# A change to a kernel

A Trainium2 kernel in raw Bass for eight cores. Each change is traced through the code before it is run; then its result is given, and at the end why.

## The inputs

From the reference program:

~~~python
kernel_name = 'mk_cond_resid_d2_seqx_r8_51d876'
~~~

The reference program's inputs, by name, type and shape, before any split over the cores:

~~~text
x: float32 [8, 128, 256]
cond_2048: float32 [8, 256]
L0_cond_Wq: float32 [128, 128]
L0_cond_Wo: float32 [128, 128]
L1_cond_ada_w: float32 [256, 1536]
L1_cond_ada_b: float32 [1536]
L1_cond_qkv_w: float32 [256, 6144]
L1_cond_qkv_b: float32 [6144]
L1_cond_out_w: float32 [2048, 256]
L1_cond_out_b: float32 [256]
L1_cond_ffn_w1: float32 [256, 1024]
L1_cond_ffn_b1: float32 [1024]
L1_cond_ffn_w2: float32 [1024, 256]
L1_cond_ffn_b2: float32 [256]
~~~

## The kernel

This version passes the check below. Parts that the changes do not touch are left out, as marked.

~~~python
from contextlib import ExitStack
import concourse.bass as bass
from concourse import mybir
F32 = mybir.dt.float32
F32R = mybir.dt.float32r
ALU = mybir.AluOpType
ACT = mybir.ActivationFunctionType
AX = mybir.AxisListType
P = 128
CORES = 8
T = 256
D = 128
NH0, DK = 8, 16
NH1, DH = 16, 128
DIM, INNER, MLP = T, NH1 * DH, 4 * T
KT = DIM // P
NEG = 1e30
LN_EPS = 1e-6
HEAD_ROWS = 32
MASK_ROW = DK
MAX_ROW = DK + 1
TILES = 2
TILE_HEADS = NH0 // TILES
HALF_SCALE1 = float(DH) ** -0.25
ROW = 32
ROWS = P // ROW
PAIRS = NH1 // 2
HPG = 4
GROUPS = NH1 // HPG
MB = MLP // P
AT = 4
V_STEPS = (0, 3, 5)
SPLIT_MB = MB - 2
FIRST_BUSY, LN_BUSY = 6, (4, 3)
X_IN, W_REP, ROLES = 0, T, T + TILES * P
FRONT = ROLES + 3
MASK, TEMB, ADA_B, QKV_B, B1 = 0, T, T + 2, T + 14, T + 62
TABLE = T + 70
def row_roles():
    import numpy as np
    t = np.zeros((P, 3), np.float32)
    for j in range(TILE_HEADS):
        o = j * HEAD_ROWS
        t[o:o + DK, 0] = DK ** -0.5
        t[o + MASK_ROW] = NEG, -NEG, 1.0
        t[o + MAX_ROW, 1] = 1.0
    return t
def build_program(nc, front, table, rows, wo_t, ada_w, w_qk, w_v, w_out, w_1, w_2, out):
    ctx = ExitStack()
    with ctx:
        def sb(name, shape, dt=F32):
            return ctx.enter_context(nc.sbuf_tensor(name, shape, dt))
        semaphores = {}
        def s(name):
            if name not in semaphores:
                semaphores[name] = ctx.enter_context(nc.semaphore("s_" + name))
            return semaphores[name]
# ... lines 58 to 67 left out
        ident = sb("ident", [P, P])
        ada = sb("ada", [P, 3, KT, 2 * DIM])
        temb_wide = sb("temb_wide", [P, KT, ROW])
        mod_rows = sb("mod_rows", [P, 2, P])
        gate_rows = sb("gate_rows", [P, 2, P])
        mod = sb("mod", [P, 8])
# ... lines 74 to 77 left out
        moments = sb("moments", [P, 2, 2])
        deviation = sb("deviation", [P, 2])
        rstd = sb("rstd", [P, 2])
# ... lines 81 to 83 left out
        left = sb("left", [P, TILES, T])
        right = sb("right", [P, TILES, T])
        left_max = sb("left_max", [P, TILES, T])
        max_cols = sb("max_cols", [P, TILES, 2, P])
# ... lines 88 to 92 left out
        w1 = exp0[:, 0:4, :, :].rearrange("p h k t -> p (h k t)").rearrange("p (k n) -> p k n", k=KT)
        w2 = exp0[:, 4:8, :, :].rearrange("p h k t -> p (h k t)").rearrange("p (m n) -> p m n", m=MB)
        wqk = sb("wqk", [P, PAIRS, KT, 4, DH])
# ... lines 96 to 105 left out
        x2 = sb("x2", [P, DIM])
        warm = sb("warm", [P, 4])
        xn = sb("xn", [P, DIM])
        x1 = sb("x1", [P, KT, D])
        x2_t = sb("x2_t", [P, KT, D])
        result = sb("result", [P, DIM])
        prob = sb("prob", [P, 2, 2, D])
        prob_t = sb("prob_t", [P, 2, 2 * D])
        at = sb("at", [P, AT, 2, D])
        x_gate = sb("x_gate", [P, DIM])
        x_base = sb("x_base", [P, DIM])
        hidden = sb("hidden", [P, MB, D])
        hidden_h = sb("hidden_h", [P, MB, D], F32R)
        hidden_l = sb("hidden_l", [P, MB, D], F32R)
        banks = [ctx.enter_context(nc.psum_tensor(f"bank{i}", [P, 512], F32)) for i in range(8)]
        bank_z, bank_values, bank_warm = banks[4:6], banks[6], banks[7]
        bank_sums, bank_context, bank_out0 = (banks[0], banks[4]), (banks[1], banks[5]), banks[6]
        bank_rows, bank_mod, bank_gates = (banks[0], banks[3], banks[0]), (banks[1], banks[5]), [banks[i] for i in (3, 4, 5, 7)]
        bank_x1 = banks[4:6]
        bank_qk = banks[0:2]
        bank_v = banks[2]
        bank_s = banks[3:5]
        bank_t, bank_o = (banks[5], banks[0]), banks[7]
        bank_a = [banks[6]] * (PAIRS - 2) + [banks[1], banks[2]]
        bank_x2 = banks[3:5]
        bank_h = [banks[i] for i in (0, 1, 2, 5)]
        bank_f = banks[6]
        def three(pe, dst, ah, al, bh, bl, start, stop):
            pe.matmul(dst, al, bh, start=start, stop=False)
            pe.matmul(dst, ah, bl, start=False, stop=False)
            return pe.matmul(dst, ah, bh, start=False, stop=stop)
        def ln_moments(dve, l, src, ready, count):
            dve.wait_ge(ready, count)
            dve.bn_stats(stats[:, l, :], src).then_inc(s(f"ln_sums{l}"), 1)
            dve.wait_ge(s(f"ln_sums{l}"), 1)
            dve.bn_aggr(moments[:, l, :], stats[:, l, :]).then_inc(s(f"ln_moments{l}"), 1)
        def ln_deviation(act, l):
            if l == 0:
                act.wait_ge(s("epsilon"), 1)
            act.wait_ge(s(f"ln_moments{l}"), 1)
            act.activation(deviation[:, l:l + 1], moments[:, l, 1:2], ACT.Sqrt, bias=epsilon[:, :]).then_inc(s(f"ln_deviation{l}"), 1)
        def ln_normal(dve, l, src):
            dve.wait_ge(s(f"ln_deviation{l}"), 1)
            dve.reciprocal(rstd[:, l:l + 1], deviation[:, l:l + 1]).then_inc(s(f"ln_rstd{l}"), 1)
            dve.wait_ge(s(f"ln_rstd{l}"), 1)
            dve.tensor_scalar(xn[:, :], src, moments[:, l, 0:1], rstd[:, l:l + 1],
                              ALU.subtract, ALU.mult).then_inc(s(f"ln_normal{l}"), 1)
        def ln_turn(pe, l, bank):
            pe.wait_ge(s(f"ln_normal{l}"), 1)
            for k in range(KT):
                pe.transpose(bank[k][:, 0:P], xn[:, k * P:(k + 1) * P], ident[:, :]).then_inc(s(f"ln_turned{l}"), 1)
        def ln_modulate_act(act, l, bank, dst):
            act.wait_ge(s("modulation"), l + 1)
            act.wait_ge(s(f"ln_turned{l}"), 1)
            act.activation(dst[:, 0, :], bank[0][:, 0:P], ACT.Identity, bias=mod[:, 4 * l:4 * l + 1],
                           scale=mod[:, 4 * l + 2:4 * l + 3]).then_inc(s(f"ln_modulated{l}"), 1)
        def ln_modulate_dve(dve, l, bank, dst):
            dve.wait_ge(s("modulation"), l + 1)
            dve.wait_ge(s(f"ln_turned{l}"), 2)
            dve.tensor_scalar(dst[:, 1, :], bank[1][:, 0:P], mod[:, 4 * l + 3:4 * l + 4], mod[:, 4 * l + 1:4 * l + 2],
                              ALU.mult, ALU.add).then_inc(s(f"ln_modulated{l}"), 1)
        blk = ctx.enter_context(nc.Block())
        @blk.sync
        def _(sp):
            def load_ada(part):
                sp.dma_start(ada[:, part, :, :].rearrange("p k n -> p (k n)"), ada_w[part]).then_inc(s(f"ld_ada{part}"), 16)
            def load_qk(p):
                sp.dma_start(wqk[:, p, :, :, :].rearrange("p k w n -> p (k w n)"), w_qk[p])\
                  .then_inc(s(f"ld_qk{p}"), 16)
            def load_chunk(what, g):
                dst = (wv if what == "v" else wo)[:, g, :, :].rearrange("p a n -> p (a n)")
                sp.dma_start(dst, (w_v if what == "v" else w_out)[g]).then_inc(s(f"ld_{what}{g}"), 16)
            sp.dma_start(head[:, :], front).then_inc(s("ld_front"), 16)
            sp.dma_start(tab[:, :], table).then_inc(s("ld_table"), 16)
            sp.wait_ge(s("ld_front"), 16)
            load_ada(0)
            sp.dma_start(w_o[:, :, :, :], wo_t).then_inc(s("ld_w_o"), 16)
            load_qk(0)
            load_ada(1)
            load_qk(1)
            load_chunk("v", 0)
            sp.dma_start(row_b[:, :, :].rearrange("p a n -> p (a n)"), rows).then_inc(s("ld_rows"), 16)
            load_chunk("o", 0)
            load_qk(2)
            load_chunk("v", 1)
            load_qk(3)
            load_chunk("o", 1)
            load_qk(4)
            load_chunk("v", 2)
            load_ada(2)
            sp.wait_ge(s("weighed"), 2)
            sp.wait_ge(s("qk_biased"), 2)
            sp.dma_start(w2.rearrange("p m n -> p (m n)"), w_2).then_inc(s("ld_w2"), 16)
            sp.wait_ge(s("qk_biased"), 3)
            load_qk(5)
            load_chunk("o", 2)
            sp.wait_ge(s("qk_biased"), 4)
            load_qk(6)
            load_chunk("v", 3)
            sp.wait_ge(s("qk_biased"), 5)
            load_qk(7)
            load_chunk("o", 3)
            sp.wait_ge(s("qk_biased"), 6)
            sp.dma_start(w1.rearrange("p k n -> p (k n)"), w_1).then_inc(s("ld_w1"), 16)
            sp.wait_ge(s("result"), 1)
            sp.dma_start(out, result[:, :]).then_inc(s("stored"), 16)
            sp.wait_ge(s("stored"), 16)
        @blk.gpsimd
        def _(pool):
            pool.memset(ident[:, :], 0.0).then_inc(s("zeroed"), 1)
            pool.memset(ones_c[:, :, :], 0.0).then_inc(s("zeroed"), 1)
            pool.wait_ge(s("zeroed"), 2)
            pool.affine_select(out=ident[:, :], in_=ident[:, :], compare_op=ALU.not_equal, fill=1.0, base=0,
                               pattern=[[-1, P]], channel_multiplier=1).then_inc(s("constants"), 1)
            for a in range(2):
                pool.memset(ones_c[:, a, 16 * a:16 * a + 16], 1.0).then_inc(s("constants"), 1)
            pool.memset(max_cols[:, :, :, :], 0.0).then_inc(s("max_columns_zeroed"), 1)
            pool.memset(v_cols[:, :, :, :, :], 0.0).then_inc(s("value_columns_zeroed"), 1)
            pool.memset(epsilon[:, :], LN_EPS).then_inc(s("epsilon"), 1)
            pool.wait_ge(s("ld_table"), 16)
            for l in range(2):
                last = pool.tensor_scalar(mod_b[:, 4 * l:4 * l + 4], tab[:, ADA_B + 6 * l:ADA_B + 6 * l + 4], 1.0, 0.0,
                                          ALU.mult, ALU.add)
            last.then_inc(s("mod_b_copied"), 1)
            pool.wait_ge(s("mod_b_copied"), 1)
            scales = mod_b[:, :].rearrange("p (l i) -> p l i", l=2)[:, :, 2:4]
            pool.tensor_scalar(scales, scales, 1.0, None, ALU.add).then_inc(s("mod_b"), 1)
            pool.tensor_scalar(temb_wide[:, :, :], temb[:, :].unsqueeze(2).to_broadcast([P, KT, ROW]), 1.0, None, ALU.mult)\
                .then_inc(s("temb_wide"), 1)
            pool.tensor_scalar(qk_b[:, :].rearrange("p (h w) -> p w h", w=2),
                               qkv_b[:, 0:2 * NH1].rearrange("p (w h) -> p w h", w=2), HALF_SCALE1, None, ALU.mult)                .then_inc(s("qk_bias"), 1)
            pool.wait_ge(s("ln_modulated0"), KT)
            pool.wait_ge(s("rows_read"), 2)
            pool.tensor_tensor(gate_rows[:, 1, :], gate_rows[:, 0, :], row_b[:, 1, :], ALU.mult).then_inc(s("gate_bias_rows"), 1)
            pool.wait_ge(s("gates"), ROWS)
            for g in range(GROUPS):
                pool.wait_ge(s(f"ld_o{g}"), 16)
                pool.tensor_tensor(wo[:, g, :, :], wo[:, g, :, :],
                                   gate_bc[:, 0, :].unsqueeze(1).to_broadcast([P, HPG, DIM]), ALU.mult)\
                    .then_inc(s("weights_gated"), 1)
            for i in range(SPLIT_MB // 2):
                two = slice(2 * i, 2 * i + 2)
                pool.wait_ge(s("w2_gated"), i + 1)
                pool.tensor_scalar(w2_h[:, two, :], w2[:, two, :], 1.0, 0.0, ALU.mult, ALU.add).then_inc(s("w2_high"), 1)
                pool.wait_ge(s("w2_high"), i + 1)
                pool.tensor_tensor(w2_l[:, two, :], w2[:, two, :], w2_h[:, two, :].bitcast(F32), ALU.subtract)\
                    .then_inc(s("w2_split"), 1)
            pool.wait_ge(s("ln_modulated1"), KT)
            pool.tensor_tensor(x_base[:, :], x_base[:, :], x2[:, :], ALU.add).then_inc(s("x_base"), 1)
        @blk.tensor
        def _(pe):
            def keep_busy(n, bank):
                for _ in range(n):
                    pe.matmul(bank[:, 0:P], ones, ones, start=True, stop=True)
            def queries(g):
                if g == 0:
                    pe.wait_ge(s("ld_front"), 16)
                pe.matmul(bank_z[g][:, 0:T], w_rep[:, g, :], x_in[:, :], start=True, stop=True).then_inc(s("queries"), 1)
            def values():
                for k in range(2):
                    mm = pe.matmul(bank_values[:, k * P:(k + 1) * P], x_in[:, k * P:(k + 1) * P], w_q,
                                   start=True, stop=True)
                mm.then_inc(s("values"), 1)
            def scores_qk(g):
                pe.wait_ge(s("right"), g + 1)
                for k in range(2):
                    for j in range(TILE_HEADS):
                        o = HEAD_ROWS * j
                        if g == 1 and k == 0 and j == 2:
                            pe.wait_ge(s("value_columns"), 1)
                        mm = pe.matmul(banks[TILE_HEADS * g + j][:, k * T:(k + 1) * T],
                                       left[o:o + MAX_ROW, g, k * P:(k + 1) * P], right[o:o + MAX_ROW, g, :],
                                       start=True, stop=True)
                        if k == 1:
                            mm.then_inc(s("scores_q"), 1)
            def max_rows(g):
                pe.wait_ge(s("row_max"), TILE_HEADS * (g + 1))
                if g == 0:
                    pe.wait_ge(s("constants"), 3)
                for k in range(2):
                    mm = pe.transpose(banks[TILE_HEADS * g][:, k * P:(k + 1) * P], max_cols[:, g, k, :], ident[:, :])
                mm.then_inc(s("max_rows"), 1)
            def scores_kq(g):
                pe.wait_ge(s("left_with_max"), g + 1)
                for k in range(2):
                    for j in range(TILE_HEADS):
                        o = HEAD_ROWS * j
                        mm = pe.matmul(banks[TILE_HEADS * g + j][:, k * T:(k + 1) * T],
                                       right[o:o + MAX_ROW + 1, g, k * P:(k + 1) * P],
                                       left_max[o:o + MAX_ROW + 1, g, :], start=True, stop=True)
                        if k == 1:
                            mm.then_inc(s("scores_k"), 1)
            def rows_of(part, last=True):
                if part == 0:
                    pe.wait_ge(s("temb_wide"), 1)
                pe.wait_ge(s(f"ld_ada{part}"), 16)
                for k in range(KT):
                    for j in range(ROWS):
                        mm = pe.matmul(bank_rows[part][ROW * j:ROW * (j + 1), 0:P], temb_wide[:, k, :],
                                       ada[:, part, k, j * P:(j + 1) * P], start=(k == 0), stop=(last and k == KT - 1))
                if last:
                    mm.then_inc(s("rows"), 1)
            def gate_rows_of():
                rows_of(1, last=False)
                pe.wait_ge(s("ld_rows"), 16)
                for j in range(ROWS):
                    mm = pe.matmul(bank_rows[1][ROW * j:ROW * (j + 1), 0:P], ones[ROW * j:ROW * j + 1, 0:ROW],
                                   row_b[ROW * j:ROW * j + 1, 0, :], start=False, stop=True)
                mm.then_inc(s("rows"), 1)
            def turn_modulation(l):
                pe.wait_ge(s("rows_read"), 1 if l == 0 else 3)
                pe.transpose(bank_mod[l][:, 0:P], mod_rows[:, l, :], ident[:, :]).then_inc(s("modulation_turned"), 1)
            def spread():
                pe.wait_ge(s("rows_read"), 2)
                pe.wait_ge(s("gate_bias_rows"), 1)
                for a in range(2):
                    for j in range(ROWS):
                        mm = pe.matmul(bank_gates[j][:, a * P:(a + 1) * P], ones[ROW * j:ROW * j + 1, :],
                                       gate_rows[ROW * j:ROW * j + 1, a, :], start=True, stop=True)
                mm.then_inc(s("spread"), 1)
            def weigh(bank, a, k, columns):
                for half in range(2):
                    for j in range(4):
                        h = 4 * a + j
                        mm = pe.matmul(bank[32 * j:32 * j + 32, 0:P], columns(k, h, half),
                                       exp0[:, h, k, half * P:(half + 1) * P],
                                       start=(k == 0 and half == 0), stop=(k == 1 and half == 1))
                return mm
            def sums(a):
                pe.wait_ge(s("exps"), TILE_HEADS * (a + 1))
                for k in range(2):
                    mm = weigh(bank_sums[a], a, k, lambda k, h, half: ones_c[:, half, :])
                mm.then_inc(s("summed"), 1)
            def context(a):
                for k in range(2):
                    mm = weigh(bank_context[a], a, k, lambda k, h, half: v_cols[:, k, h, half, :])
                mm.then_inc(s("weighed"), 1)
            def add_input():
                pe.wait_ge(s("exps"), NH0 - 1)
                pe.matmul(bank_out0[:, 0:T], ident[:, :], x_in[:, :], start=True, stop=False)
            def project(a):
                pe.wait_ge(s("normalised"), a + 1)
                if a == 0:
                    pe.wait_ge(s("ld_w_o"), 16)
                for half in range(2):
                    mm = pe.matmul(bank_out0[:, half * P:(half + 1) * P], w_o[:, a, half, :], context0[:, a, :],
                                   start=False, stop=(a == 1 and half == 1))
                mm.then_inc(s("projected"), 1)
            def busy_after(h, bank):
                pe.wait_ge(s("row_max"), h)
                keep_busy(2, bank)
            keep_busy(FIRST_BUSY, bank_warm)
            for g in range(TILES):
                queries(g)
            values()
            keep_busy(1, bank_warm)
            scores_qk(0)
            scores_qk(1)
            for h in range(TILE_HEADS - 1):
                busy_after(h + 1, banks[h])
            max_rows(0)
            keep_busy(2, banks[1])
            scores_kq(0)
            for h in range(TILE_HEADS + 1, NH0 - 1):
                busy_after(h + 1, banks[h])
            max_rows(1)
            keep_busy(2, banks[5])
            scores_kq(1)
            sums(0)
            context(0)
            add_input()
            sums(1)
            context(1)
            project(0)
            project(1)
            rows_of(0)
            gate_rows_of()
            turn_modulation(0)
            keep_busy(2, bank_warm)
            ln_turn(pe, 0, bank_x1)
            keep_busy(2, bank_warm)
            def project_qk(p):
                pe.wait_ge(s(f"ld_qk{p}"), 16)
                if p >= 2:
                    pe.wait_ge(s("qk_biased"), p - 1)
                for w in range(4):
                    for k in range(KT):
                        mm = pe.matmul(bank_qk[p % 2][:, w * D:(w + 1) * D], wqk[:, p, k, w, :], x1[:, k, :],
                                       start=(k == 0), stop=(k == KT - 1))
                mm.then_inc(s("qk_products"), 1)
            def project_v(g):
                pe.wait_ge(s(f"ld_v{g}"), 16)
                if g:
                    pe.wait_ge(s("v_read"), g)
                for k in range(KT):
                    mm = pe.matmul(bank_v[:, :], x1[:, k, :], wv[:, g, k, :], start=(k == 0), stop=(k == KT - 1))
                mm.then_inc(s("v_products"), 1)
            def scores(p):
                if p >= 2:
                    pe.wait_ge(s("exps1"), p - 1)
                pe.wait_ge(s("qk_biased"), p + 1)
                if p == 0:
                    pe.wait_ge(s("residuals"), ROWS)
                for a in range(2):
                    mm = pe.matmul(bank_s[p % 2][:, a * D:(a + 1) * D], qk[:, p % 2, 2 * a, :], qk[:, p % 2, 2 * a + 1, :],
                                   start=True, stop=True)
                mm.then_inc(s("scores"), 1)
            def turn(p):
                pe.wait_ge(s("probs"), p + 1)
                if 1 <= p < PAIRS - 1:
                    pe.wait_ge(s("probs_t"), p)
                for a in range(2):
                    mm = pe.transpose(bank_t[p // (PAIRS - 1)][:, a * D:(a + 1) * D], prob[:, p % 2, a, :], ident[:, :])
                mm.then_inc(s("probs_turned"), 1)
            def attend(p):
                pe.wait_ge(s("probs_t"), p + 1)
                pe.wait_ge(s("v_read"), p // 2 + 1)
                if p == 0:
                    pe.wait_ge(s("layer0_kept"), 1)
                if 0 < p < PAIRS - 2:
                    pe.wait_ge(s("attention"), p)
                for a in range(2):
                    j = 2 * (p % 2) + a
                    mm = pe.matmul(bank_a[p][:, a * D:(a + 1) * D], v_sb[:, (p // 2) % 2, j * DH:(j + 1) * DH],
                                   prob_t[:, p % 2, a * D:(a + 1) * D], start=True, stop=True)
                mm.then_inc(s("attended"), 1)
            def out_project(p):
                pe.wait_ge(s("attention"), p + 1)
                if p % 2 == 0:
                    pe.wait_ge(s("weights_gated"), p // 2 + 1)
                for a in range(2):
                    mm = pe.matmul(bank_o[:, 0:DIM], at[:, p % AT, a, :], wo[:, p // 2, 2 * (p % 2) + a, :],
                                   start=(p == 0 and a == 0), stop=(p == PAIRS - 1 and a == 1))
                mm.then_inc(s("out_products"), 1)
            pe.wait_ge(s("ln_modulated0"), KT)
            project_qk(0)
            project_qk(1)
            spread()
            project_v(0)
            scores(0)
            scores(1)
            for p in range(PAIRS - 2):
                project_qk(p + 2)
                turn(p)
                if p in V_STEPS:
# ... lines 451 to 463 left out
            out_project(PAIRS - 1)
            rows_of(2)
            turn_modulation(1)
            keep_busy(LN_BUSY[0], bank_h[1])
            ln_turn(pe, 1, bank_x2)
            keep_busy(LN_BUSY[1], bank_h[1])
            def ffn_in(m):
                if m == 0:
                    pe.wait_ge(s("ln_modulated1"), KT)
                    pe.wait_ge(s("ld_w1"), 16)
                if m >= len(bank_h):
                    pe.wait_ge(s("hidden"), m - len(bank_h) + 1)
                for k in range(KT):
                    mm = pe.matmul(bank_h[m % len(bank_h)][:, 0:D], w1[:, k, m * P:(m + 1) * P], x2_t[:, k, :],
                                   start=(k == 0), stop=(k == KT - 1))
                mm.then_inc(s("hidden_products"), 1)
            def ffn_out(m):
                start, stop = m == 0, m == MB - 1
                if m < SPLIT_MB:
                    pe.wait_ge(s("w2_split"), m // 2 + 1)
                    pe.wait_ge(s("hidden_low"), m + 1)
                    three(pe, bank_f[:, 0:DIM], hidden_h[:, m, :], hidden_l[:, m, :], w2_h[:, m, :], w2_l[:, m, :],
                          start, stop)
                else:
                    pe.wait_ge(s("w2_gated"), m // 2 + 1)
                    pe.wait_ge(s("hidden"), m + 1)
                    mm = pe.matmul(bank_f[:, 0:DIM], hidden[:, m, :], w2[:, m, :], start=start, stop=stop)
                if m == MB - 1:
                    mm.then_inc(s("ffn_products"), 1)
            for m in range(3):
                ffn_in(m)
            for m in range(MB):
                if m + 3 < MB:
                    ffn_in(m + 3)
                ffn_out(m)
        @blk.scalar
        def _(act):
            act.activation(warm[:, 0:1], ones[:, 0:1], ACT.Exp)
            for g in range(TILES):
                act.wait_ge(s("left"), g + 1)
                act.activation(right[:, g, :], left[:, g, :], ACT.Identity, bias=role[:, 1:2], scale=role[:, 0:1])\
                   .then_inc(s("right"), 1)
            def exponentials(h):
                act.wait_ge(s("scores_k"), h + 1)
                act.activation(exp0[:, h, :, :].rearrange("p k t -> p (k t)"), banks[h][:, :], ACT.Exp)\
                   .then_inc(s("exps"), 1)
            def value_columns():
                act.wait_ge(s("values"), 1)
                act.wait_ge(s("value_columns_zeroed"), 1)
                v = bank_values[:, 0:2 * P].rearrange("p (k h e) -> p k h e", k=2, h=NH0)
                for half in range(2):
                    for k in range(2):
                        last = act.activation(v_cols[:, k, :, half, 16 * half:16 * half + 16], v[:, k, :, :], ACT.Copy)
                last.then_inc(s("value_columns"), 1)
            value_columns()
            for h in range(NH0):
                exponentials(h)
            def read_rows(part, dst):
                act.wait_ge(s("rows"), part + 1)
                act.activation(dst, bank_rows[part][:, 0:P], ACT.Copy).then_inc(s("rows_read"), 1)
            act.activation(warm[:, 2:3], ones[:, 0:1], ACT.Sqrt)
            read_rows(0, mod_rows[:, 0, :])
            ln_deviation(act, 0)
            ln_modulate_act(act, 0, bank_x1, x1)
            read_rows(1, gate_rows[:, 0, :])
            act.activation(warm[:, 0:1], ones[:, 0:1], ACT.Exp)
            act.activation(xm[:, :], bank_out0[:, 0:T], ACT.Copy).then_inc(s("layer0_kept"), 1)
            act.wait_ge(s("spread"), 1)
            for j in range(ROWS):
                act.activation(gate_bc[:, j // 2, j % 2 * P:(j % 2 + 1) * P], bank_gates[j][:, 0:P], ACT.Copy)\
                   .then_inc(s("gates"), 1)
            def softmax_exp(p):
                act.wait_ge(s("row_max1"), p + 1)
                if p >= 2:
                    act.wait_ge(s("probs_turned"), p - 1)
                    act.wait_ge(s("inverse_sums1"), p - 1)
                for a in range(2):
                    last = act.activation(prob[:, p % 2, a, :], bank_s[p % 2][:, a * D:(a + 1) * D], ACT.Exp,
                                          bias=nmax1[:, p % 2, a:a + 1], scale=1.0, accum_out=sum1[:, p % 2, a:a + 1])
                last.then_inc(s("exps1"), 1)
            def values_out(g):
                act.wait_ge(s("v_products"), g + 1)
                if g >= 2:
                    act.wait_ge(s("attended"), 2 * (g - 1))
                act.activation(v_sb[:, g % 2, :], bank_v[:, :], ACT.Copy).then_inc(s("v_read"), 1)
            def probs_out(p):
                act.wait_ge(s("probs_turned"), p + 1)
                if p >= 2:
                    act.wait_ge(s("attended"), p - 1)
                act.activation(prob_t[:, p % 2, :], bank_t[p // (PAIRS - 1)][:, 0:2 * D], ACT.Copy).then_inc(s("probs_t"), 1)
# ... lines 554 to 562 left out
                softmax_exp(p + 2)
            probs_out(PAIRS - 1)
            act.activation(warm[:, 3:4], ones[:, 0:1], ACT.Sqrt)
            read_rows(2, mod_rows[:, 1, :])
            ln_deviation(act, 1)
            act.activation(warm[:, 1:2], nmax1[:, 0, 0:1], ACT.Gelu)
            ln_modulate_act(act, 1, bank_x2, x2_t)
            for m in range(MB):
                act.wait_ge(s("hidden_products"), m + 1)
                act.activation(hidden[:, m, :], bank_h[m % len(bank_h)][:, 0:D], ACT.Gelu,
                               bias=tab[:, B1 + m:B1 + m + 1], scale=1.0).then_inc(s("hidden"), 1)
        @blk.vector
        def _(dve):
            def left_operand(g):
                dve.wait_ge(s("queries"), g + 1)
                dve.scalar_tensor_tensor(left[:, g, :], bank_z[g][:, 0:T], role[:, 2:3], mask_bc[:, :], ALU.add, ALU.mult)\
                   .then_inc(s("left"), 1)
            def row_max(h):
                g, j = divmod(h, TILE_HEADS)
                if h == 0:
                    dve.wait_ge(s("max_columns_zeroed"), 1)
                dve.wait_ge(s("scores_q"), h + 1)
                dve.tensor_reduce(max_cols[:, g, :, HEAD_ROWS * j + MAX_ROW],
                                  banks[h][:, :].rearrange("p (k t) -> p k t", k=2), AX.X, ALU.max, negate=True)\
                   .then_inc(s("row_max"), 1)
            def left_with_max(g):
                dve.wait_ge(s("max_rows"), g + 1)
                dve.tensor_tensor(left_max[:, g, :], banks[TILE_HEADS * g][:, 0:T], left[:, g, :], ALU.add)\
                   .then_inc(s("left_with_max"), 1)
            def divide(a):
                dve.wait_ge(s("summed"), a + 1)
                dve.reciprocal(inv_sum0[:, a, :], bank_sums[a][:, 0:P]).then_inc(s("inverse_sums"), 1)
                dve.wait_ge(s("inverse_sums"), a + 1)
                dve.wait_ge(s("weighed"), a + 1)
                dve.tensor_tensor(context0[:, a, :], bank_context[a][:, 0:P], inv_sum0[:, a, :], ALU.mult)\
                   .then_inc(s("normalised"), 1)
            def modulation(l):
                dve.wait_ge(s("modulation_turned"), l + 1)
                if l == 0:
                    dve.wait_ge(s("mod_b"), 1)
                dve.tensor_tensor(mod[:, 4 * l:4 * l + 4], bank_mod[l][:, 0:P].rearrange("p (j r) -> p j r", j=ROWS)[:, :, 0],
                                  mod_b[:, 4 * l:4 * l + 4], ALU.add).then_inc(s("modulation"), 1)
            dve.wait_ge(s("ld_table"), 16)
            for g in range(TILES):
                left_operand(g)
            for h in range(TILE_HEADS + 1):
                row_max(h)
            left_with_max(0)
            for h in range(TILE_HEADS + 1, NH0):
                row_max(h)
            left_with_max(1)
            divide(0)
            divide(1)
            ln_moments(dve, 0, bank_out0[:, 0:T], s("projected"), 2)
            ln_normal(dve, 0, bank_out0[:, 0:T])
            modulation(0)
            ln_modulate_dve(dve, 0, bank_x1, x1)
            def qk_biased(p):
                dve.wait_ge(s("qk_products"), p + 1)
                if p >= 2:
                    dve.wait_ge(s("scores"), p - 1)
                if p == 0:
                    dve.wait_ge(s("qk_bias"), 1)
                dve.scalar_tensor_tensor(qk[:, p % 2, :, :], bank_qk[p % 2][:, :].rearrange("p (w n) -> p w n", w=4), HALF_SCALE1,
                                         qk_b[:, 4 * p:4 * p + 4].unsqueeze(2).to_broadcast([P, 4, D]), ALU.mult, ALU.add)                   .then_inc(s("qk_biased"), 1)
            def softmax_max(p):
                dve.wait_ge(s("scores"), p + 1)
                if p >= 2:
                    dve.wait_ge(s("exps1"), p - 1)
                dve.tensor_reduce(nmax1[:, p % 2, :], bank_s[p % 2][:, 0:2 * D].rearrange("p (a t) -> p a t", a=2),
                                  AX.X, ALU.max, negate=True).then_inc(s("row_max1"), 1)
            def softmax_divide(p):
                dve.wait_ge(s("exps1"), p + 1)
                dve.reciprocal(inv1[:, p % 2, :], sum1[:, p % 2, :]).then_inc(s("inverse_sums1"), 1)
                dve.wait_ge(s("inverse_sums1"), p + 1)
                dve.tensor_tensor(prob[:, p % 2, :, :], prob[:, p % 2, :, :],
                                  inv1[:, p % 2, :].unsqueeze(2).to_broadcast([P, 2, D]), ALU.mult)\
                   .then_inc(s("probs"), 1)
            def attention_biased(p):
                dve.wait_ge(s("attended"), p + 1)
                if p >= AT:
                    dve.wait_ge(s("out_products"), p - AT + 1)
                dve.tensor_tensor(at[:, p % AT, :, :], bank_a[p][:, 0:2 * D].rearrange("p (a n) -> p a n", a=2),
                                  qkv_b[:, 2 * NH1 + 2 * p:2 * NH1 + 2 * p + 2].unsqueeze(2).to_broadcast([P, 2, D]),
                                  ALU.add).then_inc(s("attention"), 1)
            def gate_w2(i):
                if i == 0:
                    dve.wait_ge(s("ld_w2"), 16)
                two = slice(2 * i, 2 * i + 2)
                dve.tensor_tensor(w2[:, two, :], w2[:, two, :], gate_bc[:, 1, :].unsqueeze(1).to_broadcast([P, 2, DIM]),
                                  ALU.mult).then_inc(s("w2_gated"), 1)
            def residuals():
                dve.wait_ge(s("layer0_kept"), 1)
                for j in range(ROWS):
                    half = slice(j % 2 * P, (j % 2 + 1) * P)
                    dve.wait_ge(s("gates"), j + 1)
                    dve.tensor_tensor((x_gate if j < 2 else x_base)[:, half], bank_gates[j][:, P:2 * P], xm[:, half], ALU.add)\
                       .then_inc(s("residuals"), 1)
# ... lines 661 to 668 left out
            for p in range(PAIRS - 2):
                if p:
                    qk_biased(p + 2)
                if 1 <= p <= MB // 2:
                    gate_w2(p - 1)
                softmax_max(p + 2)
                attention_biased(p)
                softmax_divide(p + 2)
            attention_biased(PAIRS - 2)
            attention_biased(PAIRS - 1)
            dve.wait_ge(s("out_products"), PAIRS)
            dve.tensor_tensor(x2[:, :], bank_o[:, 0:DIM], x_gate[:, :], ALU.add).then_inc(s("attention_out"), 1)
            ln_moments(dve, 1, x2[:, :], s("attention_out"), 1)
            ln_normal(dve, 1, x2[:, :])
            modulation(1)
            ln_modulate_dve(dve, 1, bank_x2, x2_t)
            for m in range(SPLIT_MB):
                dve.wait_ge(s("hidden"), m + 1)
                dve.tensor_copy(hidden_h[:, m, :], hidden[:, m, :]).then_inc(s("hidden_high"), 1)
                dve.wait_ge(s("hidden_high"), m + 1)
                dve.tensor_tensor(hidden_l[:, m, :], hidden[:, m, :], hidden_h[:, m, :].bitcast(F32), ALU.subtract)\
                   .then_inc(s("hidden_low"), 1)
            dve.wait_ge(s("ffn_products"), 1)
            dve.wait_ge(s("x_base"), 1)
            dve.tensor_tensor(result[:, :], bank_f[:, 0:DIM], x_base[:, :], ALU.add).then_inc(s("result"), 1)
def lay_out(inputs):
    import numpy as np
# ... lines 696 to 701 left out
    for half in range(2):
# ... lines 703 to 728 left out
def kernel(**inputs):
# ... lines 730 to 734 left out
    aps = {n: nc.dram_tensor(n + "_dram", a.shape, mybir.dt.from_np(a.dtype), kind="ExternalInput").ap()
           for n, a in cores[0].items()}
    aps["out"] = nc.dram_tensor("out_dram", (D, DIM), F32, kind="ExternalOutput").ap()
# ... lines 738 to 742 left out
~~~

## The check

Each version is built for the chip and then run in the instruction-level simulator with its race detector on. The run must end, and the outputs must be finite and agree with the reference within bounds. A version can fail by a data race, a semaphore race, a deadlock, NaN or inf, wrong values, a read of memory that it has not written, or a refusal by the build. The simulator fills memory that was never written with NaN and refuses most reads of bytes that still belong to an earlier tile.

## Change 1, to the kernel above

~~~diff
--- before.py
+++ after.py
@@ -21,6 +21,7 @@
 MAX_ROW = DK + 1
 TILES = 2
 TILE_HEADS = NH0 // TILES
+SETS = (0, 4), (4, 2), (6, 2)
 HALF_SCALE1 = float(DH) ** -0.25
 ROW = 32
 ROWS = P // ROW
@@ -118,9 +119,10 @@
         hidden_h = sb("hidden_h", [P, MB, D], F32R)
         hidden_l = sb("hidden_l", [P, MB, D], F32R)
         banks = [ctx.enter_context(nc.psum_tensor(f"bank{i}", [P, 512], F32)) for i in range(8)]
+        bank_maxima = (banks[0], banks[4], banks[7])
         bank_z, bank_values, bank_warm = banks[4:6], banks[6], banks[7]
         bank_sums, bank_context, bank_out0 = (banks[0], banks[4]), (banks[1], banks[5]), banks[6]
-        bank_rows, bank_mod, bank_gates = (banks[0], banks[3], banks[0]), (banks[1], banks[5]), [banks[i] for i in (3, 4, 5, 7)]
+        bank_rows, bank_mod, bank_gates = (banks[6], banks[3], banks[0]), (banks[2], banks[5]), [banks[i] for i in (3, 4, 5, 7)]
         bank_x1 = banks[4:6]
         bank_qk = banks[0:2]
         bank_v = banks[2]
@@ -148,22 +150,24 @@
             dve.wait_ge(s(f"ln_deviation{l}"), 1)
             dve.reciprocal(rstd[:, l:l + 1], deviation[:, l:l + 1]).then_inc(s(f"ln_rstd{l}"), 1)
             dve.wait_ge(s(f"ln_rstd{l}"), 1)
-            dve.tensor_scalar(xn[:, :], src, moments[:, l, 0:1], rstd[:, l:l + 1],
-                              ALU.subtract, ALU.mult).then_inc(s(f"ln_normal{l}"), 1)
+            for k in range(KT):
+                half = slice(k * P, (k + 1) * P)
+                dve.tensor_scalar(xn[:, half], src[:, half], moments[:, l, 0:1], rstd[:, l:l + 1],
+                                  ALU.subtract, ALU.mult).then_inc(s(f"ln_normal{l}"), 1)
         def ln_turn(pe, l, bank):
-            pe.wait_ge(s(f"ln_normal{l}"), 1)
             for k in range(KT):
+                pe.wait_ge(s(f"ln_normal{l}"), k + 1)
                 pe.transpose(bank[k][:, 0:P], xn[:, k * P:(k + 1) * P], ident[:, :]).then_inc(s(f"ln_turned{l}"), 1)
-        def ln_modulate_act(act, l, bank, dst):
+        def ln_modulate_act(act, l, k, bank, dst):
             act.wait_ge(s("modulation"), l + 1)
-            act.wait_ge(s(f"ln_turned{l}"), 1)
-            act.activation(dst[:, 0, :], bank[0][:, 0:P], ACT.Identity, bias=mod[:, 4 * l:4 * l + 1],
-                           scale=mod[:, 4 * l + 2:4 * l + 3]).then_inc(s(f"ln_modulated{l}"), 1)
-        def ln_modulate_dve(dve, l, bank, dst):
+            act.wait_ge(s(f"ln_turned{l}"), k + 1)
+            act.activation(dst[:, k, :], bank[k][:, 0:P], ACT.Identity, bias=mod[:, 4 * l + k:4 * l + k + 1],
+                           scale=mod[:, 4 * l + 2 + k:4 * l + 3 + k]).then_inc(s(f"ln_modulated{l}_{k}"), 1)
+        def ln_modulate_dve(dve, l, k, bank, dst):
             dve.wait_ge(s("modulation"), l + 1)
-            dve.wait_ge(s(f"ln_turned{l}"), 2)
-            dve.tensor_scalar(dst[:, 1, :], bank[1][:, 0:P], mod[:, 4 * l + 3:4 * l + 4], mod[:, 4 * l + 1:4 * l + 2],
-                              ALU.mult, ALU.add).then_inc(s(f"ln_modulated{l}"), 1)
+            dve.wait_ge(s(f"ln_turned{l}"), k + 1)
+            dve.tensor_scalar(dst[:, k, :], bank[k][:, 0:P], mod[:, 4 * l + 2 + k:4 * l + 3 + k], mod[:, 4 * l + k:4 * l + k + 1],
+                              ALU.mult, ALU.add).then_inc(s(f"ln_modulated{l}_{k}"), 1)
         blk = ctx.enter_context(nc.Block())
         @blk.sync
         def _(sp):
@@ -234,7 +238,7 @@
                 .then_inc(s("temb_wide"), 1)
             pool.tensor_scalar(qk_b[:, :].rearrange("p (h w) -> p w h", w=2),
                                qkv_b[:, 0:2 * NH1].rearrange("p (w h) -> p w h", w=2), HALF_SCALE1, None, ALU.mult)                .then_inc(s("qk_bias"), 1)
-            pool.wait_ge(s("ln_modulated0"), KT)
+            pool.wait_ge(s("ln_modulated0_1"), 1)
             pool.wait_ge(s("rows_read"), 2)
             pool.tensor_tensor(gate_rows[:, 1, :], gate_rows[:, 0, :], row_b[:, 1, :], ALU.mult).then_inc(s("gate_bias_rows"), 1)
             pool.wait_ge(s("gates"), ROWS)
@@ -250,7 +254,7 @@
                 pool.wait_ge(s("w2_high"), i + 1)
                 pool.tensor_tensor(w2_l[:, two, :], w2[:, two, :], w2_h[:, two, :].bitcast(F32), ALU.subtract)\
                     .then_inc(s("w2_split"), 1)
-            pool.wait_ge(s("ln_modulated1"), KT)
+            pool.wait_ge(s("ln_modulated1_0"), 1)
             pool.tensor_tensor(x_base[:, :], x_base[:, :], x2[:, :], ALU.add).then_inc(s("x_base"), 1)
         @blk.tensor
         def _(pe):
@@ -268,35 +272,46 @@
                 mm.then_inc(s("values"), 1)
             def scores_qk(g):
                 pe.wait_ge(s("right"), g + 1)
-                for k in range(2):
-                    for j in range(TILE_HEADS):
-                        o = HEAD_ROWS * j
-                        if g == 1 and k == 0 and j == 2:
-                            pe.wait_ge(s("value_columns"), 1)
-                        mm = pe.matmul(banks[TILE_HEADS * g + j][:, k * T:(k + 1) * T],
-                                       left[o:o + MAX_ROW, g, k * P:(k + 1) * P], right[o:o + MAX_ROW, g, :],
-                                       start=True, stop=True)
-                        if k == 1:
-                            mm.then_inc(s("scores_q"), 1)
-            def max_rows(g):
-                pe.wait_ge(s("row_max"), TILE_HEADS * (g + 1))
-                if g == 0:
+                for two in ((0, 1), (2, 3)):
+                    if g == 1 and two[0] == 2:
+                        pe.wait_ge(s("value_columns"), 1)
+                    for k in range(2):
+                        for j in two:
+                            o = HEAD_ROWS * j
+                            mm = pe.matmul(banks[TILE_HEADS * g + j][:, k * T:(k + 1) * T],
+                                           left[o:o + MAX_ROW, g, k * P:(k + 1) * P], right[o:o + MAX_ROW, g, :],
+                                           start=True, stop=True)
+                            if k == 1:
+                                mm.then_inc(s("scores_q"), 1)
+            def max_rows(i):
+                first, n = SETS[i]
+                g, o = first // TILE_HEADS, HEAD_ROWS * (first % TILE_HEADS)
+                m = HEAD_ROWS * n
+                pe.wait_ge(s("row_max"), first + n)
+                if i == 0:
                     pe.wait_ge(s("constants"), 3)
                 for k in range(2):
-                    mm = pe.transpose(banks[TILE_HEADS * g][:, k * P:(k + 1) * P], max_cols[:, g, k, :], ident[:, :])
+                    mm = pe.matmul(bank_maxima[i][o:o + m, k * P:(k + 1) * P], max_cols[:, g, k, o:o + m], ident[:, :],
+                                   start=True, stop=True)
                 mm.then_inc(s("max_rows"), 1)
-            def scores_kq(g):
-                pe.wait_ge(s("left_with_max"), g + 1)
-                for k in range(2):
-                    for j in range(TILE_HEADS):
-                        o = HEAD_ROWS * j
-                        mm = pe.matmul(banks[TILE_HEADS * g + j][:, k * T:(k + 1) * T],
-                                       right[o:o + MAX_ROW + 1, g, k * P:(k + 1) * P],
-                                       left_max[o:o + MAX_ROW + 1, g, :], start=True, stop=True)
-                        if k == 1:
-                            mm.then_inc(s("scores_k"), 1)
+            def scores_kq(i):
+                first, n = SETS[i]
+                pe.wait_ge(s("left_with_max"), i + 1)
+                if i == 2:
+                    pe.wait_ge(s("rows_read"), 1)
+                for two in range(first, first + n, 2):
+                    for k in range(2):
+                        for h in range(two, two + 2):
+                            g, j = divmod(h, TILE_HEADS)
+                            o = HEAD_ROWS * j
+                            mm = pe.matmul(banks[h][:, k * T:(k + 1) * T],
+                                           right[o:o + MAX_ROW + 1, g, k * P:(k + 1) * P],
+                                           left_max[o:o + MAX_ROW + 1, g, :], start=True, stop=True)
+                            if k == 1:
+                                mm.then_inc(s("scores_k"), 1)
             def rows_of(part, last=True):
                 if part == 0:
+                    pe.wait_ge(s("row_max"), NH0 - 1)
                     pe.wait_ge(s("temb_wide"), 1)
                 pe.wait_ge(s(f"ld_ada{part}"), 16)
                 for k in range(KT):
@@ -366,21 +381,25 @@
             max_rows(0)
             keep_busy(2, banks[1])
             scores_kq(0)
-            for h in range(TILE_HEADS + 1, NH0 - 1):
+            for h in range(TILE_HEADS, TILE_HEADS + 2):
                 busy_after(h + 1, banks[h])
-            max_rows(1)
-            keep_busy(2, banks[5])
-            scores_kq(1)
+                if h == 5:
+                    max_rows(1)
+                    scores_kq(1)
+            rows_of(0)
+            max_rows(2)
+            pe.wait_ge(s("exps"), 1)
+            keep_busy(2, banks[0])
+            scores_kq(2)
             sums(0)
             context(0)
+            turn_modulation(0)
             add_input()
             sums(1)
             context(1)
             project(0)
             project(1)
-            rows_of(0)
             gate_rows_of()
-            turn_modulation(0)
             keep_busy(2, bank_warm)
             ln_turn(pe, 0, bank_x1)
             keep_busy(2, bank_warm)
@@ -392,6 +411,14 @@
                     for k in range(KT):
                         mm = pe.matmul(bank_qk[p % 2][:, w * D:(w + 1) * D], wqk[:, p, k, w, :], x1[:, k, :],
                                        start=(k == 0), stop=(k == KT - 1))
+                mm.then_inc(s("qk_products"), 1)
+            def project_first_qk():
+                pe.wait_ge(s("ld_qk0"), 16)
+                for k in range(KT):
+                    pe.wait_ge(s(f"ln_modulated0_{k}"), 1)
+                    for w in range(4):
+                        mm = pe.matmul(bank_qk[0][:, w * D:(w + 1) * D], wqk[:, 0, k, w, :], x1[:, k, :],
+                                       start=(k == 0 and w == 0), stop=(k == KT - 1 and w == 3))
                 mm.then_inc(s("qk_products"), 1)
             def project_v(g):
                 pe.wait_ge(s(f"ld_v{g}"), 16)
@@ -437,8 +464,7 @@
                     mm = pe.matmul(bank_o[:, 0:DIM], at[:, p % AT, a, :], wo[:, p // 2, 2 * (p % 2) + a, :],
                                    start=(p == 0 and a == 0), stop=(p == PAIRS - 1 and a == 1))
                 mm.then_inc(s("out_products"), 1)
-            pe.wait_ge(s("ln_modulated0"), KT)
-            project_qk(0)
+            project_first_qk()
             project_qk(1)
             spread()
             project_v(0)
@@ -467,10 +493,16 @@
             keep_busy(LN_BUSY[0], bank_h[1])
             ln_turn(pe, 1, bank_x2)
             keep_busy(LN_BUSY[1], bank_h[1])
+            def first_ffn_in():
+                pe.wait_ge(s("ld_w1"), 16)
+                for k in range(KT):
+                    pe.wait_ge(s(f"ln_modulated1_{k}"), 1)
+                    for m in range(len(bank_h)):
+                        mm = pe.matmul(bank_h[m][:, 0:D], w1[:, k, m * P:(m + 1) * P], x2_t[:, k, :],
+                                       start=(k == 0), stop=(k == KT - 1))
+                        if k == KT - 1:
+                            mm.then_inc(s("hidden_products"), 1)
             def ffn_in(m):
-                if m == 0:
-                    pe.wait_ge(s("ln_modulated1"), KT)
-                    pe.wait_ge(s("ld_w1"), 16)
                 if m >= len(bank_h):
                     pe.wait_ge(s("hidden"), m - len(bank_h) + 1)
                 for k in range(KT):
@@ -490,11 +522,10 @@
                     mm = pe.matmul(bank_f[:, 0:DIM], hidden[:, m, :], w2[:, m, :], start=start, stop=stop)
                 if m == MB - 1:
                     mm.then_inc(s("ffn_products"), 1)
-            for m in range(3):
-                ffn_in(m)
+            first_ffn_in()
             for m in range(MB):
-                if m + 3 < MB:
-                    ffn_in(m + 3)
+                if 0 < m <= MB - len(bank_h):
+                    ffn_in(m + len(bank_h) - 1)
                 ffn_out(m)
         @blk.scalar
         def _(act):
@@ -516,15 +547,16 @@
                         last = act.activation(v_cols[:, k, :, half, 16 * half:16 * half + 16], v[:, k, :, :], ACT.Copy)
                 last.then_inc(s("value_columns"), 1)
             value_columns()
-            for h in range(NH0):
-                exponentials(h)
             def read_rows(part, dst):
                 act.wait_ge(s("rows"), part + 1)
                 act.activation(dst, bank_rows[part][:, 0:P], ACT.Copy).then_inc(s("rows_read"), 1)
+            for h in range(NH0):
+                exponentials(h)
+                if h == 2:
+                    read_rows(0, mod_rows[:, 0, :])
             act.activation(warm[:, 2:3], ones[:, 0:1], ACT.Sqrt)
-            read_rows(0, mod_rows[:, 0, :])
             ln_deviation(act, 0)
-            ln_modulate_act(act, 0, bank_x1, x1)
+            ln_modulate_act(act, 0, 0, bank_x1, x1)
             read_rows(1, gate_rows[:, 0, :])
             act.activation(warm[:, 0:1], ones[:, 0:1], ACT.Exp)
             act.activation(xm[:, :], bank_out0[:, 0:T], ACT.Copy).then_inc(s("layer0_kept"), 1)
@@ -566,7 +598,7 @@
             read_rows(2, mod_rows[:, 1, :])
             ln_deviation(act, 1)
             act.activation(warm[:, 1:2], nmax1[:, 0, 0:1], ACT.Gelu)
-            ln_modulate_act(act, 1, bank_x2, x2_t)
+            ln_modulate_act(act, 1, 1, bank_x2, x2_t)
             for m in range(MB):
                 act.wait_ge(s("hidden_products"), m + 1)
                 act.activation(hidden[:, m, :], bank_h[m % len(bank_h)][:, 0:D], ACT.Gelu,
@@ -585,9 +617,12 @@
                 dve.tensor_reduce(max_cols[:, g, :, HEAD_ROWS * j + MAX_ROW],
                                   banks[h][:, :].rearrange("p (k t) -> p k t", k=2), AX.X, ALU.max, negate=True)\
                    .then_inc(s("row_max"), 1)
-            def left_with_max(g):
-                dve.wait_ge(s("max_rows"), g + 1)
-                dve.tensor_tensor(left_max[:, g, :], banks[TILE_HEADS * g][:, 0:T], left[:, g, :], ALU.add)\
+            def left_with_max(i):
+                first, n = SETS[i]
+                g, o = first // TILE_HEADS, HEAD_ROWS * (first % TILE_HEADS)
+                m = HEAD_ROWS * n
+                dve.wait_ge(s("max_rows"), i + 1)
+                dve.tensor_tensor(left_max[o:o + m, g, :], bank_maxima[i][o:o + m, 0:T], left[o:o + m, g, :], ALU.add)\
                    .then_inc(s("left_with_max"), 1)
             def divide(a):
                 dve.wait_ge(s("summed"), a + 1)
@@ -608,15 +643,17 @@
             for h in range(TILE_HEADS + 1):
                 row_max(h)
             left_with_max(0)
-            for h in range(TILE_HEADS + 1, NH0):
+            for h in range(TILE_HEADS + 1, NH0 - 1):
                 row_max(h)
             left_with_max(1)
+            row_max(NH0 - 1)
+            left_with_max(2)
             divide(0)
+            modulation(0)
             divide(1)
             ln_moments(dve, 0, bank_out0[:, 0:T], s("projected"), 2)
-            ln_normal(dve, 0, bank_out0[:, 0:T])
-            modulation(0)
-            ln_modulate_dve(dve, 0, bank_x1, x1)
+            ln_normal(dve, 0, bank_out0)
+            ln_modulate_dve(dve, 0, 1, bank_x1, x1)
             def qk_biased(p):
                 dve.wait_ge(s("qk_products"), p + 1)
                 if p >= 2:
@@ -679,9 +716,9 @@
             dve.wait_ge(s("out_products"), PAIRS)
             dve.tensor_tensor(x2[:, :], bank_o[:, 0:DIM], x_gate[:, :], ALU.add).then_inc(s("attention_out"), 1)
             ln_moments(dve, 1, x2[:, :], s("attention_out"), 1)
-            ln_normal(dve, 1, x2[:, :])
             modulation(1)
-            ln_modulate_dve(dve, 1, bank_x2, x2_t)
+            ln_normal(dve, 1, x2)
+            ln_modulate_dve(dve, 1, 0, bank_x2, x2_t)
             for m in range(SPLIT_MB):
                 dve.wait_ge(s("hidden"), m + 1)
                 dve.tensor_copy(hidden_h[:, m, :], hidden[:, m, :]).then_inc(s("hidden_high"), 1)
~~~

### Trace

1. Hunks in diff order.
 - New `SETS` and `bank_maxima` (banks 0, 4, 7). `bank_rows[0]` moves from bank 0 to bank 6, and `bank_mod[0]` from bank 1 to bank 2.
 - `ln_normal` works in two halves of `xn`. `ln_turn` waits per half, and `ln_modulate_*` take `k` and use semaphores `ln_modulated{l}_{k}`.
 - Two Pool waits are renamed.
 - `scores_qk` runs in head pairs. `max_rows`, `scores_kq` and `left_with_max` work by set.
 - `rows_of(0)` and `turn_modulation(0)` move earlier on PE.
 - `project_first_qk` and `first_ffn_in` are added, and the ffn loop is shifted.
 - ACT reads rows 0 after exponential 2 and modulates half 0 in layer 0, half 1 in layer 1.
 - DVE runs `row_max(7)` after `left_with_max(1)` and moves both `modulation` calls.

2. `scores_qk`. Pair (0,1) runs k=0 for j=0,1, then k=1 for j=0,1, with one `scores_q` increment per head. The count reaches h+1 exactly when head h has both halves, so `row_max(h)` reads finished data. For g=1 the wait on `value_columns` precedes banks 6 and 7, so ACT has read the values out of bank 6 first. The removed per-j wait is covered.

3. `max_rows` by set.
 - i=0: o=0, m=128, bank 0, waits `row_max` 4.
 - i=1: g=1, o=0, m=64, bank 4 partitions 0:64, waits 6.
 - i=2: o=64, m=64, bank 7 partitions 64:128, waits 8.
 The matmul is `max_cols[...].T @ ident`, shape [m,128], which equals the transpose values. Output partitions 64:128 are an aligned column tile. Could `row_max(6)` write `max_cols` while set 1 is read? It writes column 64+17=81, while the matmul reads 0:64, so the elements differ. The zeroing by Pool was waited for at h=0. Bank 4 was read by `row_max(4)` before count 5, and bank 7 by `row_max(7)` before count 8.

4. `left_with_max` takes one PSUM and one SBUF input at the same partitions: 0:128, 0:64, 64:128. Together the sets write all of `left_max` that `scores_kq` reads. `scores_kq(1)` writes banks 4 and 5 after `left_with_max` 2. `scores_kq(2)` writes banks 6 and 7 after 3, and after `rows_read` 1. `scores_k` rises in head order 0..7, matching `exponentials`.

5. Does the new order deadlock?
 - PE: `max_rows(1)`, `scores_kq(1)`, `rows_of(0)`, `max_rows(2)`, wait `exps` 1, `scores_kq(2)`.
 - DVE: `row_max` 0..4, set 0, 5, 6, set 1, 7, set 2. Set 1 needs only `max_rows` 2, which needs `row_max` 6.
 - ACT: exponentials 0..2 need `scores_k` 3 from set 0, then `rows` 1, which needs `row_max` 7, `temb_wide` and `ld_ada0`. None of these depends on ACT's later work.
 No cycle is present.

6. Bank 6 as `bank_rows[0]`. `rows_of(0)` waits `row_max` 7, so `row_max(6)` has read it. Its four 32-partition outputs each start at k=0 in their own quadrant. ACT's read gives `rows_read` 1 before head 6 overwrites. `add_input` waits `exps` 7, so exponential 6 has been read. `keep_busy(2, banks[0])` follows `exps` 1, so head 0 was consumed.

7. Bank 2 as `bank_mod[0]`. `turn_modulation(0)` follows `sums(0)`, which waited `exps` 4, so exponential 2 is done. DVE `modulation(0)` reads it between the divides; PE waits on no divide before issuing that transpose. `project_v(0)` later writes bank 2, after `project_first_qk` waited for both modulated halves, each of which waits `modulation` 1. That closes the reuse.

8. `project_first_qk`: k outer, w inner, with start only at k=0, w=0. The Trainium skill's PSUM page says that the first start clears the bits of the whole bank over the written quadrants, and later matmuls overwrite where the bit is clear. So w=1,2,3 at k=0 overwrite, and k=1 adds, over disjoint columns and all 128 partitions. The sums are right.

9. `first_ffn_in` writes banks 0, 1, 2, 5, one group per bank, with four ordered increments. Bank 5 held `bank_mod[1]`; DVE's `ln_modulate_dve(dve, 1, 0, ...)` comes after `modulation(1)` and waits for it, so k=0's wait orders the reuse. Bank 0's rows were read before `turn_modulation(1)`. The loop gives `ffn_in` 4..7 at m=1..4, each waiting `hidden` 1..4. All eight are issued.

10. DVE `modulation(1)` before `ln_normal(1)` needs `modulation_turned` 2, which PE produces from `rows_read` 3; ACT's row read stands before its `ln_deviation(act, 1)`. It does not depend on `ln_normal1`. Pool's `x_base` addition waits `ln_modulated1_0`, produced by DVE after it wrote `x2`, and `x_base` was written far earlier. Pool's gate product still waits `rows_read` 2, which implies `ld_rows`.

11. Halved `ln_normal(0)`. `xn` half 0 is read by PE while half 1 is written: disjoint bytes. Bank 6, though, is read by both DVE halves, and ACT later runs `act.activation(xm[:, :], bank_out0[:, 0:T], ACT.Copy)`. Formerly `ln_turned0` 1 implied the whole `ln_normal`. Now it implies half 0 only, and `modulation(0)` has moved ahead of `ln_normal`. `read_rows(1)` waits `rows` 2, which adds no DVE order. So is DVE's half-1 read of bank 6 ordered before ACT's read? By semaphores it is not. Both are reads, so no bytes can change. The PSUM page warns that simultaneous ScalarE and VectorE reads of one bank and quadrant also collide. In time, half 1 is issued directly behind half 0 with no wait between them. ACT's copy comes only after a transpose, a modulating activation, a row read and an Exp activation, so overlap is remote. The exposure remains for a check that orders reads by semaphores alone.

12. The next write of bank 6, `attend(0)`, waits `layer0_kept` and `probs_t`. Its chain includes `ln_modulated0_1`, which follows half 1 through `ln_turned0` 2. No write meets that read.

13. Left-out lines cover some declarations, the middle of the attention loops, `kernel` and `lay_out`; the diff does not alter them.

14. Values, accumulation and waits hold. The one weak place is the unordered pair of reads of bank 6, possible as a bank conflict but far apart in execution and harmless to data. The riskiest new write is `rows_of(0)` into bank 6, held by `row_max` 7 and `rows_read` 1. The forecast is a pass, with a bank conflict as the alternative.

Verdict before the run: it passes the check (chance of passing: 64 in 100).

### Result

The version failed with a data race.

~~~text
PsumBankConflict: PSUM bank conflict (core 0): Activation READ(bank6) and the earlier DVE READ(bank6) both use PSUM bank 6, partitions 0-31, and nothing orders them: the earlier instruction is DVE instruction #23 and engine Activation is only synchronized with DVE instructions through #22.
Prior Instruction I-830 : DVE TensorScalarPtr out=[dt.float32@xn_set+128:[[256, 128], [1, 128]]] in=[dt.float32@bank6_set+128:[[512, 128], [1, 128]], dt.float32@moments_set:[[4, 128], [1, 1]], dt.float32@rstd_set:[[2, 128], [1, 1]]] op0=AluOpType.subtract reverse0=False op1=AluOpType.mult reverse1=False apply_transpose=False is_tensor_scalar_addr=False is_scalar_tensor_tensor=False is_tensor_tensor_scan=False negate_second_output=False  update:S[s_ln_normal0]++1
Current Instruction I-680 : ACT Activation out=[dt.float32@xm_set:[[256, 128], [1, 256]]] in=[dt.float32@bank6_set:[[512, 128], [1, 256]], 0, 1, 0] func=ActivationFunctionType.Copy  update:S[s_layer0_kept]++1
~~~

## Trying a fix

Step 11 found this. I-830, DVE instruction #23, is `ln_normal(0)`'s half 1; I-680 is ACT's copy into `xm`. ACT's synchronization reaches only #22. The copy needs `ln_normal0` at `KT`; waiting there leaves half 0 free to proceed early. Layer 1 reads `x2` from SBUF.

~~~diff
--- before.py
+++ after.py
@@ -560,4 +560,5 @@
             read_rows(1, gate_rows[:, 0, :])
             act.activation(warm[:, 0:1], ones[:, 0:1], ACT.Exp)
+            act.wait_ge(s("ln_normal0"), KT)
             act.activation(xm[:, :], bank_out0[:, 0:T], ACT.Copy).then_inc(s("layer0_kept"), 1)
             act.wait_ge(s("spread"), 1)
~~~

Both halves increment `ln_normal0` on DVE, so count 2 orders both bank 6 reads before the ACT copy. DVE needs `ln_deviation0`, issued earlier by ACT, and never waits for `layer0_kept` before these halves, so the wait closes no cycle. The other moved bank uses were recounted and look ordered; a later conflict hidden by this first stop remains the main risk. Chance of passing: 88 in 100.

The patched version passed the check.

The pass confirms that the added wait orders the copy behind both halves, and the check found no second fault behind the first; the patched version was not run on a chip. The patch cures the fault with only the order needed. It gives up just the freedom of the `xm` copy to start before half 1 is done. The halved normalisation and the early first transpose stay, and the printed lines show no second place to mend.

## Why change 1 failed

Two engines on one PSUM bank and quadrant need an order between them, reads included: the check demands it, and the Trainium skill's PSUM page gives the rule. Before the change one `tensor_scalar` read all of the bank's data ahead of the first transpose, so `ln_turned0` count 1 covered it; `modulation(0)` after it on DVE covered it again. After the change count 1 covers only half 0, and `modulation(0)` stands ahead of both halves, so neither wait reaches half 1. On a chip an overlap would raise `PSUM_COLLISION` and mostly give wrong read data.

The trace in hindsight. Step 11 found the exact pair and answered its own question, "By semaphores it is not", then set it aside with "overlap is remote". Distance in time was taken as protection, although the check runs a race detector and the PSUM page asks for a semaphore guard by bank and quadrant. "Both are reads, so no bytes can change" misleads too: the stored bytes stay, but that page measured colliding reads returning wrong data, ScalarE with VectorE included. Step 14 repeats it as "harmless to data", and forecasts a pass over an order the trace had shown to be missing. Its opening, "Values, accumulation and waits hold", is false for the waits: one was missing before ACT's copy, and the patched version supplies it. The printed waits of `ln_turn` and `ln_modulate_act` were enough to decide.

Step 7 says "each of which waits `modulation` 1", which holds, and step 12's chain for the next write holds too. Neither orders the two reads.

To carry over. When one instruction that signals completion is split into parts with rising counts, recheck every engine that relied on the old count, including engines that only read the same PSUM bank. A gap in time on another queue is no order.
